# A change to a kernel

A Trainium2 kernel in raw Bass. Each change is traced through the code before it is run; then its result is given, and at the end why.

## The inputs

From the reference program:

~~~python
kernel_name = 'mk_decoder_postln_d1_seqx_r4_e0d5b6'
~~~

The reference program's inputs, by name, type and shape:

~~~text
x: float32 [2, 1024, 256]
ctx_1024: float32 [2, 77, 256]
mask_BxSxS2_ik1: int32 [2, 1024, 77]
L0_attn_Wq: float32 [256, 256]
L0_attn_Wk: float32 [256, 256]
L0_attn_Wv: float32 [256, 256]
L0_xattn_Wq: float32 [256, 256]
L0_xattn_bq: float32 [256]
L0_xattn_Wk: float32 [256, 256]
L0_xattn_bk: float32 [256]
L0_xattn_Wv: float32 [256, 256]
L0_xattn_bv: float32 [256]
L0_xattn_Wo: float32 [256, 256]
L0_xattn_bo: float32 [256]
L0_ffn_Wg: float32 [256, 8]
L0_ffn_bg: float32 [8]
L0_ffn_W1: float32 [8, 256, 512]
L0_ffn_b1: float32 [8, 512]
L0_ffn_W2: float32 [8, 512, 256]
L0_ffn_b2: float32 [8, 256]
L0_ffn_gamma: float32 [256]
L0_ffn_beta: float32 [256]
~~~

## The kernel

This version passes the check below. Parts that the changes do not touch are left out, as marked.

~~~python
from contextlib import ExitStack
import concourse.bass as bass
from concourse import mybir
ALU = mybir.AluOpType
ACT = mybir.ActivationFunctionType
AX_X = mybir.AxisListType.X
F32 = mybir.dt.float32
BF16 = mybir.dt.bfloat16
I32 = mybir.dt.int32
U32 = mybir.dt.uint32
P = 128
B, S, D = 2, 1024, 256
H, HD = 16, 16
SC = 77
NE, F = 8, 512
NT = B * S // P
C2 = D // P
TG = B * S // 512
GH = 4
NG = H // GH
NGRP = B * NG
KT = S // P
UNITS = 2 * NGRP
STEPS = KT * GH
VW = 32
PR = 8
EPS = 1e-5
INV4 = 0.25
MASKED = -4.0e9
NO_CAP = 3.0e38
SR = 4
FAR = 3
HALF = H // 2
VC = -(-HALF * SC // P)
VROWS = [min(P, HALF * SC - c * P) for c in range(VC)]
TURNS = [[(h, c) for c in range(VC - 1)] for h in range(2)] + [[(h, VC - 1) for h in range(2)]]
V_RUNS = []
# ... lines 38 to 42 left out
        V_RUNS.append((_h, _s, _n, _r // P, _r % P))
        _s += _n
MAXROW = 96
KROWS = 98
AHEAD = 6
Q_BLOCKS = ((0, 0, 3), (48, 0, 2), (80, 0, 1))
K_BLOCKS = ((0, 0, 1), (16, 0, 1), (32, 0, 1), (48, 1, 1), (64, 1, 1), (80, 2, 1))
EC = 17
MASK_STEPS = 9
SOON = 13
LATE = 6
LOADS = len(Q_BLOCKS) + len(K_BLOCKS)
FC = F // P
def build(nc, t):
    with ExitStack() as ctx:
        def sb(name, shape, dt=F32):
            return ctx.enter_context(nc.sbuf_tensor(name, shape, dt))
        def sem(name):
            return ctx.enter_context(nc.semaphore(name))
        bank = [ctx.enter_context(nc.psum_tensor(f"bank{i}", [P, 512], F32)) for i in range(4, 8)]
        quad = ctx.enter_context(nc.psum_tensor("quad", [P, 4, 512], F32))
        bank = [quad[:, i, :] for i in range(4)] + [b[:, :] for b in bank]
        scratch = {w: nc.dram_tensor(f"{w}_parts", (2 * B, 3, HD, 2 * GH * S), BF16, kind="Internal").ap()
                   for w in "qk"}
        ident = sb("ident", [P, P])
        ident16 = sb("ident16", [P, P], BF16)
        block8 = sb("block8", [P, 8])
        iota8 = sb("iota8", [P, NE])
        w_in = {n: sb(n, [P, C2, D]) for n in ("wq", "wk", "wv", "cwq", "cwk", "cwv", "cwo")}
        xres = sb("xres", [P, NT, D])
        attn = sb("attn", [P, 4, 4, 4, GH * HD])
        acc = attn[:, :, :, :, :].rearrange("p a k q c -> p (a k q c)").rearrange("p (n d) -> p n d", d=D)
# ... lines 75 to 82 left out
        maski = cap[:, :, :].bitcast(I32)
        power = sb("power", [P, NT])
        rows = {n: sb(f"{n}_row", [P, D]) for n in ("cbv", "cbo", "gamma", "beta")}
        cbq, cbk = sb("cbq", [P, 2]), sb("cbk", [P, 2])
        wg = sb("wg", [P, C2, NE])
        bg = sb("bg", [P, NE])
        b1 = sb("b1", [P, NE, FC])
        one = sb("one", [P, 1])
        b1e = sb("b1e", [P, 2, FC])
        b2d = sb("b2d", [P, 4, D])
        credit = sb("credit", [P, 8])
        first = ctx.enter_context(ExitStack())
        def sb1(name, shape, dt=F32):
            return first.enter_context(nc.sbuf_tensor(name, shape, dt))
        xT = sb1("xT", [P, C2, B * S])
        parts = sb1("parts", [P, 3, 3, 512], BF16)
        rest = sb1("rest", [P, 2, 512])
        stacks = [(sb1(f"qstack{i}", [P, 2, GH, 512], BF16), sb1(f"kstack{i}", [P, GH, S], BF16)) for i in (1, 0)][::-1]
        qstack, kstack = zip(*stacks)
# ... lines 102 to 113 left out
        w2 = [[sb(f"w2_{i}{j}", [P, FC, D], BF16) for j in "hl"] for i in range(2)]
        x1 = sb("x1", [P, 4, D])
        x2T = sb("x2T", [P, C2, B * S])
        x2h = sb("x2h", [P, C2, B * S], BF16)
        x2l = sb("x2l", [P, C2, B * S], BF16)
        logits = sb("logits", [P, NT, NE])
        top = sb("top", [P, NT, 8])
        topi = sb("topi", [P, NT, 8], U32)
        topf = sb("topf", [P, NT, 8])
        gw = sb("gw", [P, NT, 4])
        pick = sb("pick", [P, 2, NT, NE])
        gates = sb("gates", [P, NT, NE])
        gT = sb("gT", [P, P])
        second = ctx.enter_context(ExitStack())
        def sb2(name, shape, dt=F32):
            return second.enter_context(nc.sbuf_tensor(name, shape, dt))
        x1T = sb2("x1T", [P, C2, 512])
        q2T = sb2("q2T", [P, 2, 512])
        sc2 = sb2("sc2", [P, SR, H, SC])
        max2 = sb2("max2", [P, SR, H])
        sum2 = sb2("sum2", [P, SR, H])
        inv2 = sb2("inv2", [P, SR, H])
# ... lines 136 to 160 left out
        v2_placed, v2_zeroed = sem("v2_placed"), sem("v2_zeroed")
        q2_ready, q2_done = sem("q2_ready"), sem("q2_done")
        s2_ready, s2_taken, s2_max, s2_shifted, p2_exp = map(sem, ("s2_ready", "s2_taken", "s2_max", "s2_shifted", "p2_exp"))
        s2_summed, s2_recip, p2_done, p2_turned, pT_done = map(sem, ("s2_summed", "s2_recip", "p2_done", "p2_turned", "pT_done"))
        o2_ready, o2T_done = sem("o2_ready"), sem("o2T_done")
        y2_ready, y2_done = sem("y2_ready"), sem("y2_done")
        x2_done, x2_turned, x2T_done, x2h_done, x2l_done = map(sem, ("x2_done", "x2_turned", "x2T_done", "x2h_done", "x2l_done"))
        logits_ready, gap_done, gap_exp, stat_done, mom_done = map(sem, ("logits_ready", "gap_done", "gap_exp", "stat_done", "mom_done"))
        pool_chain, xb_done = sem("pool_chain"), sem("xb_done")
        logits_taken = sem("logits_taken")
        gates_done, gates_turned, gT_done, bias_ready, acc_set = map(sem, ("gates_done", "gates_turned", "gT_done", "bias_ready", "acc_set"))
        w_fetched = [sem("w1_fetched"), sem("w2_fetched")]
        out_done = sem("out_done")
        w_split = sem("w_split")
        h_ready, hid_done, hh_done, hl_done = map(sem, ("h_ready", "hid_done", "hh_done", "hl_done"))
        e_ready, e_added = sem("e_ready"), sem("e_added")
        block = ctx.enter_context(nc.Block())
        ORDER = [(0, 0), (0, 1), (1, 0), (0, 2), (1, 1), (0, 3), (1, 2), (1, 3)]
        MOMENTS = [o for o in ORDER if o[1] < TG - 1]
        EARLY = [(0, p) for p in range(16)] + [(1, p) for p in range(AHEAD)]
        EARLY = [EARLY[2 * i:2 * i + 2] for i in range(8)] + [[e] for e in EARLY[16:20]] + [EARLY[20:]]
        X1_BANK, Q2_BANK = [0, 6, 6, 6], [2, 6, 6, 6]
        DIVIDED = ((1,), (1, 2), (), (1,))
        START2 = (2, 3, 5)
        LOGITS_BANK = [0, 1, 2, 4]
        NORM2 = (5, 8, 12)
        QK_JOBS, V_JOBS = 4 * TG, 2 * TG
        QK_BANK = [4 + n % 2 for n in range(QK_JOBS)]
        V_BANK = [6 + m % 2 for m in range(V_JOBS)]
        def unit_slot(k):
            return (k // 2) % 2
        @block.sync
        def _(sp):
            sp.dma_start(w_in["wq"][:, :, :], t["wqT"].rearrange("(c p) n -> p c n", p=P)).then_inc(w_loaded[0], 16)
            for g in range(TG):
                sp.dma_start(xT[:, :, g * 512:(g + 1) * 512],
                             t["xT"].rearrange("(c p) n -> p c n", p=P)[:, :, g * 512:(g + 1) * 512]).then_inc(xT_loaded[g], 16)
                if g == 0:
                    for i, n in enumerate(("wk", "wv")):
                        sp.dma_start(w_in[n][:, :, :], t[n + "T"].rearrange("(c p) n -> p c n", p=P)).then_inc(w_loaded[i + 1], 16)
                    sp.dma_start(ident[:, :], t["ident"]).then_inc(loaded["const_loaded"], 16)
            def load_late():
                late = [(w_in[n][:, :, :], t[n].rearrange("(c p) n -> p c n", p=P)) for n in ("cwq", "cwo")]
                late += [(b2d[:, :, :], t["b2d"]), (b1[:, :, :], t["b1"].rearrange("e (c p) -> p e c", p=P)),
                         (maski, t["mask"].rearrange("(n p) s -> p n s", p=P)),
                         (xres[:, :, :], t["x"].rearrange("(n p) d -> p n d", p=P))]
                assert len(late) == LATE
                with nc.allow_non_contiguous_dma(reason="the small bias of the experts goes over the partitions"):
                    for dst, src in late:
                        sp.dma_start(dst, src).then_inc(loaded["late_loaded"], 16)
            def store_parts(n):
                g, job = n // 4, n % 4
                w, half, b = "qk"[job // 2], job % 2, g // 2
                sp.wait_ge(parts_done, n + 1)
                for part in range(3):
                    layout = {"q": "d (h j s) -> h j d s", "k": "d (j h s) -> h j d s"}[w]
                    dst = scratch[w][b * 2 + half, part, :, :].rearrange(layout, h=2, s=512)[g % 2]
                    sp.dma_start(dst, parts[:, n % 3, part, :]).then_inc(parts_stored[n % 3], 16)
            def load_group(pair, slot):
                for row, part, n in Q_BLOCKS:
                    src = scratch["q"][bass.ds(pair, 1), part:part + n, :, :].rearrange("o r d (h g s) -> g (o r d) h s", h=2, g=2)[slot]
                    sp.dma_start(qstack[slot][row:row + n * HD, :, :, :].rearrange("p h j s -> p h (j s)"), src).then_inc(stack_loaded[slot], 16)
                for row, part, n in K_BLOCKS:
                    src = scratch["k"][bass.ds(pair, 1), part:part + n, :, :].rearrange("o r d (g s) -> g (o r d) s", g=2)[slot]
                    sp.dma_start(kstack[slot][row:row + n * HD, :, :].rearrange("p j s -> p (j s)"), src).then_inc(stack_loaded[slot], 16)
                sp.dma_start(vslot[slot][:, :, :, :].rearrange("p k j c -> p (k j c)"),
                             v_all[:, bass.ds(pair * 2 + slot, 1), :, :, :].rearrange("p o k j c -> p (o k j c)")).then_inc(vslot_loaded[slot], 16)
            def load_negmax(rows_done, k1):
                slot, half = unit_slot(k1), k1 % 2
                sp.wait_ge(neg_rows, rows_done)
                for part in range(2):
                    sp.dma_start(qstack[slot][MAXROW + part:MAXROW + part + 1, half, :, :],
                                 negrows[part * 16:part * 16 + 16, k1 % 2, :]).then_inc(neg_loaded, 16)
# ... lines 234 to 253 left out
            def sp_unit(it, k, last):
                u = it * 4 + k
                if not (last and k == 3):
                    load_negmax(u + 2, k + 1)
                if k % 2 == 1 and not last:
                    sp.wait_ge(probs_used, u * STEPS + (STEPS + PR))
                    load_group(it + 1, unit_slot(k))
            def fetch_expert(e):
                sp.dma_start(w1raw[:, :, :], t["w1"][bass.ds(e, 1), :, :].rearrange("o (c p) f -> p (o c) f", p=P)).then_inc(w_fetched[0], 16)
                sp.dma_start(w2raw[:, :, :], t["w2"][bass.ds(e, 1), :, :].rearrange("o (c p) f -> p (o c) f", p=P)).then_inc(w_fetched[1], 16)
            load_late()
            fetch_expert(0)
# ... lines 266 to 277 left out
            for n in range(NT):
                sp.wait_ge(out_done, n + 1)
                sp.dma_start(out_v[:, n, :], acc[:, n, :]).then_inc(out_stored, 16)
            sp.wait_ge(out_stored, 16 * NT)
        @block.tensor
        def _(pe):
# ... lines 284 to 316 left out
            def max_pair(u, k, p, halves=(0, 1)):
                slot, half, j, qt = unit_slot(k), k % 2, p // 4, p % 4
                if 0 in halves:
                    pe.wait_ge(max_taken, u * 16 + p + 1)
                q = qstack[slot][0:MAXROW, half, j, qt * P:qt * P + P]
                for e in halves:
                    mm = pe.matmul(bank[2 * (p % 2) + e], q, kstack[slot][0:MAXROW, j, e * 512:e * 512 + 512],
                                   start=True, stop=True)
                if e == 1:
                    mm.then_inc(max_ready, 1)
            def turn_negmax(u, k, first=False):
                if first:
                    pe.wait_ge(v_done, V_JOBS - 2)
                else:
                    pe.wait_ge(o_normed, u)
                pe.wait_ge(neg_parts, u + 1)
                pe.transpose(bank[7].bitcast(BF16)[0:32, 0:P], negparts[:, k % 2, :], ident16[:, :]).then_inc(neg_turned, 1)
            def scores(u, k, i):
                slot, half, kt, j = unit_slot(k), k % 2, i // 4, i % 4
                pe.wait_ge(probs_ready, u * STEPS + i + 1)
                mm = pe.matmul(bank[4 + i % 2], kstack[slot][0:KROWS, j, kt * P:kt * P + P],
                               qstack[slot][0:KROWS, half, j, :], start=True, stop=True)
                mm.then_inc(scores_ready, 1)
                return mm
            def values(u, k, i):
                slot, kt, j = unit_slot(k), i // 4, i % 4
                pe.wait_ge(probs_ready, u * STEPS + i + 3)
                pe.matmul(bank[6][32 * j:32 * j + VW, :], vslot[slot][:, kt, j, :], probs[:, i % PR, :],
                          start=(kt == 0), stop=(kt == KT - 1), skip_group_check=True).then_inc(probs_used, 1)
# ... lines 346 to 364 left out
            def next_pairs():
                for u, p in slices.pop(0):
                    if (u, p) == (1, 0):
                        turn_negmax(0, 0, first=True)
                    max_pair(u, u, p)
# ... lines 370 to 376 left out
            def turn_x1(g):
                pe.wait_ge(x1_done, g * 4 + 4)
                if g == 0:
                    pe.wait_ge(max_taken, UNITS * 16 + 2)
                elif g == 1:
                    pe.wait_ge(o_normed, UNITS + 1)
                elif g > 1:
                    pe.wait_ge(y2_done, g * 4 - 4)
                for c in range(C2):
                    for i in range(4):
                        tr = pe.transpose(bank[X1_BANK[g] + c][:, i * P:i * P + P], x1[:, i, c * P:c * P + P], ident[:, :])
                    tr.then_inc(x1_turned, 1)
            def project_q2(g, half):
                if half == 0:
                    pe.wait_ge(x1T_done, g * 2 + 2)
                for c in range(C2):
                    mm = pe.matmul(bank[Q2_BANK[g] + half], w_in["cwq"][:, c, half * P:half * P + P], x1T[:, c, :], start=(c == 0), stop=(c == C2 - 1))
                mm.then_inc(q2_ready, 1)
# ... lines 395 to 407 left out
            def turn_probs(n, between):
                pe.wait_ge(p2_done, n + 1)
                for j, chunks in enumerate(TURNS):
                    m = 3 * n + j
                    if m >= 2:
                        pe.wait_ge(pT_done, m - 1)
                    for k, (half, c) in enumerate(chunks):
                        flat = sc2[:, n % SR, half * HALF:(half + 1) * HALF, :].rearrange("p h s -> p (h s)")
                        tr = pe.transpose(bank[4 + m % 2][0:VROWS[c], k * P:k * P + P], flat[:, c * P:c * P + VROWS[c]], ident[:, :])
                    tr.then_inc(p2_turned, 1)
                    if j:
                        between(j - 1)
# ... lines 420 to 431 left out
            def project_o2(g):
                pe.wait_ge(o2T_done, g * 2 + 2)
                for i in range(4):
                    for c in range(C2):
                        mm = pe.matmul(bank[6 + i // 2][:, (i % 2) * D:(i % 2 + 1) * D], o2T[:, c, i * P:i * P + P], w_in["cwo"][:, c, :],
                                       start=(c == 0), stop=(c == C2 - 1))
                    mm.then_inc(y2_ready, 1)
            def turn_x2(g):
                pe.wait_ge(x2_done, g * 4 + 4)
                if g:
                    pe.wait_ge(x2l_done, g * 2)
                else:
                    pe.wait_ge(y2_done, 4 * (TG - 1))
                for c in range(C2):
                    for i in range(4):
                        tr = pe.transpose(bank[6 + c][:, i * P:i * P + P], xres[:, 4 * g + i, c * P:c * P + P], ident[:, :])
                    tr.then_inc(x2_turned, 1)
            def logits2(g):
                pe.wait_ge(x2T_done, 2 * g + 2)
                pe.wait_ge(s2_taken, NT)
                for i in range(4):
                    for c in range(C2):
                        mm = pe.matmul(bank[LOGITS_BANK[g]][:, i * NE:(i + 1) * NE], x2T[:, c, (4 * g + i) * P:(4 * g + i + 1) * P], wg[:, c, :],
                                       start=(c == 0), stop=(c == C2 - 1))
                mm.then_inc(logits_ready, 1)
            pairs = [(1, p) for p in range(AHEAD, 16)] + [(2, p) for p in range(AHEAD - 1)]
            when = [pairs[2 * m:2 * m + 2] for m in range(KT)]
            SPREAD = (1, 2, 1)
            TURN = 6
            def unit(it, k, last):
                u = it * 4 + k
                def ahead(i):
                    if i < STEPS:
                        scores(u, k, i)
                    elif not (last and k == 3):
                        if i == STEPS:
                            pe.wait_ge(neg_loaded, u * 32 + 64)
                        scores(u + 1, k + 1, i - STEPS)
                def pair(a, p, halves=(0, 1)):
                    if last and k + a > 3:
                        return
                    if (a, p) == (2, 0) and k % 2 == 0 and 0 in halves:
                        n_load = it + 1 + (1 if k + 2 > 3 else 0)
                        pe.wait_ge(stack_loaded[unit_slot(k + 2)], n_load * 16 * LOADS)
                    max_pair(u + a, k + a, p, halves)
                def heads(m):
                    if m == 0:
                        if k % 2 == 0:
                            pe.wait_ge(vslot_loaded[unit_slot(k)], 16 * (it + 1))
                        pe.wait_ge(o_copied, u + 1)
                    for j in range(GH):
                        values(u, k, GH * m + j)
# ... lines 484 to 515 left out
                for qt in range(4):
                    tr = pe.transpose(bank[7][:, qt * P:qt * P + P], outT[:, qt * P:qt * P + P], ident[:, :])
                tr.then_inc(o_turned, 1)
            with pe.Fori(0, 3) as it:
                for k in range(4):
# ... lines 521 to 526 left out
                def next_scores(half):
                    if n + FAR < NT:
                        scores2(n + FAR, half)
# ... lines 530 to 544 left out
            def hidden(e, eo, g):
                n = (e * 2 + eo) * TG + g
                if g == 0:
                    pe.wait_ge(w_split, (e * 2 + eo) * 5 + 5)
                (wh, wl), tok = w1[eo], slice(g * 512, g * 512 + 512)
                for fc in range(FC):
                    pe.wait_ge(hid_done, n * FC + fc + 1)
                    terms = [(w, x, c) for c in range(C2) for w, x in ((wh, x2h), (wh, x2l), (wl, x2h))]
                    for k, (w, x, c) in enumerate(terms):
                        mm = pe.matmul(bank[fc], w[:, c, fc * P:fc * P + P], x[:, c, tok], start=(k == 0), stop=(k == len(terms) - 1))
                    mm.then_inc(h_ready, 1)
            def output(e, eo, g):
                n = (e * 2 + eo) * TG + g
                wh, wl = w2[eo]
                pe.wait_ge(hl_done, n * FC + 2 * FC)
                for i in range(4):
                    pe.wait_ge(e_added, n * 4 + i + 1)
                    terms = [(a, w, fc) for fc in range(FC) for a, w in ((hh, wh), (hl, wh), (hh, wl))]
                    for k, (a, w, fc) in enumerate(terms):
                        mm = pe.matmul(bank[4 + i][:, 0:D], a[:, g % 2, fc, i * P:i * P + P], w[:, fc, :], start=(k == 0), stop=(k == len(terms) - 1))
                    mm.then_inc(e_ready, 1)
            def expert_pair(e, last):
                for k in range(2 * TG):
                    if k < 2 * TG - 1:
                        hidden(e, (k + 1) // TG, (k + 1) % TG)
                    elif not last:
                        hidden(e + 1, 0, 0)
                    output(e, k // TG, k % TG)
            pe.wait_ge(logits_taken, TG - 1)
            hidden(0, 0, 0)
            pe.wait_ge(y2_done, NT)
            turn_x2(TG - 1)
            logits2(TG - 1)
            pe.wait_ge(x2l_done, 2 * TG)
            pe.wait_ge(gates_done, 1)
            pe.transpose(bank[5][:, 0:P], gates[:, :, :].rearrange("p n e -> p (n e)"), ident[:, :]).then_inc(gates_turned, 1)
            pe.wait_ge(gT_done, 1)
            for n in range(NT):
                q, row = n // 2, n // 4 * 32
                if n % 2 == 0 and q >= 4:
                    pe.wait_ge(acc_set, q - 3)
                mm = pe.matmul(bank[4 + q % 4][:, (n % 2) * D:(n % 2 + 1) * D], gT[row:row + 32, :], b2d[row:row + 32, n % 4, :], start=True, stop=True)
                if n % 2:
                    mm.then_inc(bias_ready, 1)
            pe.wait_ge(acc_set, NT // 2)
            with pe.Fori(0, NE // 2 - 1) as e:
                expert_pair(e, False)
            expert_pair(NE // 2 - 1, True)
        @block.vector
        def _(dve):
            def split(n):
                hi, mid, low = (parts[:, n % 3, i, :] for i in range(3))
                dve.wait_ge(hi_done, n + 1)
                dve.tensor_tensor(rest[:, n % 2, :], bank[QK_BANK[n]], hi, ALU.subtract).then_inc(rest_done, 1)
                dve.wait_ge(rest_done, n + 1)
                dve.tensor_copy(mid, rest[:, n % 2, :]).then_inc(mid_done, 1)
                dve.wait_ge(mid_done, n + 1)
                dve.tensor_tensor(low, rest[:, n % 2, :], mid, ALU.subtract).then_inc(parts_done, 1)
            for n in range(QK_JOBS - 4):
                split(n)
            dve.wait_ge(cross_ready, 2)
            dve.tensor_tensor(v2[:, :, :], bank[7][0:SC, :].rearrange("p (b d) -> p b d", b=B),
                              rows["cbv"][0:SC, :].rearrange("p (o d) -> p o d", o=1).to_broadcast([SC, B, D]), ALU.add).then_inc(v2_done, 1)
            def reduce_max(u, k, p):
                dve.wait_ge(max_ready, u * 16 + p + 1)
                dve.tensor_reduce(rowmax[:, k % 2, p:p + 1], quad[:, 2 * (p % 2):2 * (p % 2) + 2, :].rearrange("p a n -> p (a n)"),
                                  AX_X, ALU.max).then_inc(max_taken, 1)
            def negate(u, k):
                m, hi, low = rowmax[:, k % 2, :], negparts[:, k % 2, 0:16], negparts[:, k % 2, 16:32]
                dve.wait_ge(max_taken, u * 16 + 18)
                dve.tensor_scalar(hi, m, -1.0, None, ALU.mult).then_inc(neg_hi, 1)
                dve.wait_ge(neg_hi, u + 1)
                dve.scalar_tensor_tensor(low, m, -1.0, hi, ALU.mult, ALU.subtract).then_inc(neg_parts, 1)
                dve.wait_ge(neg_turned, u + 1)
                dve.tensor_copy(negrows[:, k % 2, :], bank[7].bitcast(BF16)[0:32, 0:P]).then_inc(neg_rows, 1)
# ... lines 620 to 626 left out
            links = [0]
            def mark(ins):
                ins.then_inc(chain, 1)
                links[0] += 1
                return links[0]
            def link(ins):
                dve.wait_ge(chain, mark(ins))
            roots = [0]
            MEAN, VAR, RSTD, T0, T1, ROOT = range(6)
            def start_moments(lo, hi):
                row = [lnv[:, i, lo:hi] for i in range(8)]
                me, ve, mo, vo = (stats[:, lo:hi, i] for i in (1, 2, 4, 5))
                dve.tensor_tensor(row[T1], ve, vo, ALU.add).then_inc(chain, 1)
                dve.tensor_tensor(row[MEAN], me, mo, ALU.add).then_inc(chain, 1)
                links[0] += 2
                link(dve.tensor_tensor(row[T0], me, mo, ALU.subtract))
                dve.tensor_scalar(row[MEAN], row[MEAN], 0.5, None, ALU.mult).then_inc(chain, 1)
                dve.tensor_tensor(row[T0], row[T0], row[T0], ALU.mult).then_inc(chain, 1)
                links[0] += 2
                link(dve.tensor_scalar(row[T1], row[T1], 1.0 / D, EPS, ALU.mult, ALU.add))
                dve.scalar_tensor_tensor(row[VAR], row[T0], 0.25, row[T1], ALU.mult, ALU.add).then_inc(root_wanted, 1)
            def root_moments(lo, hi):
                row = [lnv[:, i, lo:hi] for i in range(8)]
                roots[0] += 1
                dve.wait_ge(root_done, roots[0])
                link(dve.tensor_tensor(row[T0], row[ROOT], row[ROOT], ALU.mult))
                link(dve.scalar_tensor_tensor(row[T0], row[T0], -0.5, row[VAR], ALU.mult, ALU.mult))
                link(dve.scalar_tensor_tensor(row[RSTD], row[T0], 1.5, row[ROOT], ALU.add, ALU.mult))
            def moments(lo, hi):
                start_moments(lo, hi)
                root_moments(lo, hi)
            def add_attention(tiles):
                marks = {}
                for n in list(tiles) + [None]:
                    if n is not None:
                        b, h, q = n // 8, n // 4 % 2, n % 4
                        xv = xres[:, n, :].rearrange("p (g f c) -> p g f c", g=2, f=2)
                        marks[n] = mark(dve.tensor_tensor(xv, xv, attn_v[:, b, h, q], ALU.add))
                    for m in [m for m in marks if n is None or m < n]:
                        dve.wait_ge(chain, marks.pop(m))
                        bn = dve.bn_stats(stats[:, m, :], xres[:, m, :])
                return bn
            attn_v = attn[:, :, :, :, :].rearrange("p (b g) (f h) q c -> p b h q g f c", b=B, h=2)
            def norm_tile(out, n, src=xres):
                return dve.tensor_scalar(out, src[:, bass.ds(n, 1), :].rearrange("p o d -> p (o d)"),
                                         lnv[:, MEAN, bass.ds(n, 1)], lnv[:, RSTD, bass.ds(n, 1)], ALU.subtract, ALU.mult)
            def norm_x1(g):
                if g:
                    dve.wait_ge(x1_turned, g * 2)
                    dve.wait_ge(x1b_done, 4 * g)
                for i in range(4):
                    n = g * 4 + i
                    dve.tensor_scalar(x1[:, i, :], xres[:, n, :], lnv[:, MEAN, n:n + 1], lnv[:, RSTD, n:n + 1],
                                      ALU.subtract, ALU.mult).then_inc(x1_done, 1)
            def take(n):
                dve.wait_ge(s2_ready, n + 1)
                if n >= SR:
                    dve.wait_ge(p2_turned, 3 * (n - SR) + 3)
                dve.tensor_tensor(sc2[:, n % SR, :, :].rearrange("p (e h) s -> p e h s", e=4),
                                  quad[:, :, 0:4 * SC].rearrange("p e (h s) -> p e h s", s=SC),
                                  cap[:, n:n + 1, :].rearrange("p o (u s) -> p o u s", u=1).to_broadcast([P, 4, 4, SC]),
                                  ALU.min).then_inc(s2_taken, 1)
                dve.wait_ge(s2_taken, n + 1)
                dve.tensor_reduce(max2[:, n % SR, :], sc2[:, n % SR, :, :], AX_X, ALU.max).then_inc(s2_max, 1)
            def sum_probs(n):
                dve.wait_ge(p2_exp, n + 1)
                dve.tensor_reduce(sum2[:, n % SR, :], sc2[:, n % SR, :, :], AX_X, ALU.add).then_inc(s2_summed, 1)
                dve.wait_ge(s2_summed, n + 1)
                dve.reciprocal(inv2[:, n % SR, :], sum2[:, n % SR, :]).then_inc(s2_recip, 1)
            def residual2(g):
                dve.wait_ge(x1b_done, 4 * g + 4)
                for i in range(5):
                    n = 4 * g + i
                    if i < 4:
                        dve.wait_ge(y2_ready, (n | 1) + 1)
                        dve.tensor_tensor(xres[:, n, :], bank[6 + i // 2][:, (i % 2) * D:(i % 2 + 1) * D], xres[:, n, :], ALU.add).then_inc(y2_done, 1)
                    if i:
                        dve.wait_ge(y2_done, n)
                        bn = dve.bn_stats(stats[:, n - 1, :], xres[:, n - 1, :])
                return bn
            def norm_x2(g):
                for n in range(4 * g, 4 * g + 4):
                    dve.tensor_scalar(xres[:, n, :], xres[:, n, :], lnv[:, MEAN, n:n + 1], lnv[:, RSTD, n:n + 1],
                                      ALU.subtract, ALU.mult).then_inc(x2_done, 1)
# ... lines 711 to 722 left out
            def low_x2(g, c):
                dve.wait_ge(x2h_done, g * 2 + c + 1)
                dve.tensor_tensor(x2l[:, c, g * 512:g * 512 + 512], bank[6 + c], x2h[:, c, g * 512:g * 512 + 512],
                                  ALU.subtract).then_inc(x2l_done, 1)
            def unit(it, k, last):
                u = it * 4 + k
# ... lines 729 to 801 left out
            top_two(TG - 1)
            dve.tensor_tensor(gw[:, :, 0], top[:, :, 1], top[:, :, 0], ALU.subtract).then_inc(gap_done, 1)
            link(dve.tensor_copy(topf[:, :, :], topi[:, :, :]))
            for j in range(2):
                eq = dve.tensor_tensor(pick[:, j, :, :], iota8[:, :].rearrange("p (o e) -> p o e", o=1).to_broadcast([P, NT, NE]),
                                       topf[:, :, j:j + 1].to_broadcast([P, NT, NE]), ALU.is_equal)
            dve.wait_ge(gap_exp, 1)
            link(dve.tensor_scalar(gw[:, :, 3], gw[:, :, 1], 1.0, None, ALU.add))
            link(dve.reciprocal(gw[:, :, 2], gw[:, :, 3]))
            link(dve.tensor_tensor(gw[:, :, 3], gw[:, :, 1], gw[:, :, 2], ALU.mult))
            for j in range(2):
                pk = dve.tensor_tensor(pick[:, j, :, :], pick[:, j, :, :], gw[:, :, 2 + j:3 + j].to_broadcast([P, NT, NE]), ALU.mult)
            link(pk)
            dve.tensor_tensor(gates[:, :, :], pick[:, 0, :, :], pick[:, 1, :, :], ALU.add).then_inc(gates_done, 1)
            dve.wait_ge(gates_turned, 1)
            dve.tensor_copy(gT[:, :], bank[5][:, 0:P]).then_inc(gT_done, 1)
            def split_hidden(e, eo, g):
                n = (e * 2 + eo) * TG + g
                for fc in range(FC):
                    m = n * FC + fc
                    dve.wait_ge(hid_done, m + FC + 1)
                    if fc == 0:
                        dve.wait_ge(e_ready, n * 4 + (EC - 4))
                    dve.tensor_copy(hh[:, g % 2, fc, :], hid[:, fc, :]).then_inc(hh_done, 1)
                    dve.wait_ge(hh_done, m + 1)
                    dve.tensor_tensor(hl[:, g % 2, fc, :], hid[:, fc, :], hh[:, g % 2, fc, :], ALU.subtract).then_inc(hl_done, 1)
            def add_expert(e, eo, g):
                n = (e * 2 + eo) * TG + g
                for i in range(4):
                    dve.wait_ge(e_ready, n * 4 + (i + 1 + EC))
                    if i == 0:
                        dve.wait_ge(e_added, n * 4 + 4)
                    dve.scalar_tensor_tensor(acc[:, g * 4 + i, :], bank[4 + i][:, 0:D],
                                             gates[:, g * 4 + i, bass.ds(e * 2 + eo, 1)], acc[:, g * 4 + i, :],
                                             ALU.mult, ALU.add).then_inc(e_added, 1)
            def expert_pair(e, last):
                for k in range(2 * TG):
                    if k < 2 * TG - 1:
                        split_hidden(e, (k + 1) // TG, (k + 1) % TG)
                    elif not last:
                        split_hidden(e + 1, 0, 0)
                    add_expert(e, k // TG, k % TG)
                    if last and k >= TG:
                        finish(k - TG)
            def group_stats(g):
                for n in range(4 * g, 4 * g + 4):
                    bn = dve.bn_stats(stats[:, n, :], acc[:, n, :])
                    bn.then_inc(stat_done, 1)
                return bn
            def await_moments(k, g):
                if g < TG - 1:
                    dve.wait_ge(mom_done, MOMENTS.index((k, g)) + 1)
                else:
                    dve.wait_ge(stat_done, 4 * ORDER.index((k, g)) + 4)
                    moments(4 * g, 4 * g + 4)
            def first_norm(g):
                await_moments(0, g)
                if g == 0:
                    dve.wait_ge(xb_done, 1)
                tiles = range(4 * g, 4 * g + 4)
                for n in tiles:
                    ins = dve.scalar_tensor_tensor(acc[:, n, :], acc[:, n, :], lnv[:, MEAN, n:n + 1], rows["gamma"][:, :], ALU.subtract, ALU.mult)
                link(ins)
                for n in tiles:
                    ins = dve.scalar_tensor_tensor(acc[:, n, :], acc[:, n, :], lnv[:, RSTD, n:n + 1], xres[:, n, :], ALU.mult, ALU.add)
                link(ins)
                group_stats(g)
            def last_norm(g):
                await_moments(1, g)
                for n in range(4 * g, 4 * g + 4):
                    dve.tensor_scalar(acc[:, n, :], acc[:, n, :], lnv[:, MEAN, n:n + 1], lnv[:, RSTD, n:n + 1],
                                      ALU.subtract, ALU.mult).then_inc(out_done, 1)
            def finish(g):
                dve.wait_ge(e_added, 4 * (NE - 1) * TG + 4 * g + 8)
                group_stats(g)
                if g:
                    first_norm(g - 1)
                if g > 1:
                    last_norm(g - 2)
            for q in range(NT // 2):
                dve.wait_ge(bias_ready, q + 1)
                dve.tensor_tensor(acc[:, 2 * q:2 * q + 2, :], bank[4 + q % 4].rearrange("p (n d) -> p n d", d=D),
                                  xres[:, 2 * q:2 * q + 2, :], ALU.add).then_inc(acc_set, 1)
            split_hidden(0, 0, 0)
            dve.wait_ge(acc_set, NT // 2)
            with dve.Fori(0, NE // 2 - 1) as e:
                expert_pair(e, False)
            expert_pair(NE // 2 - 1, True)
            first_norm(TG - 1)
            for g in range(TG - 2, TG):
                last_norm(g)
        @block.scalar
        def _(act):
            def high(n):
                act.wait_ge(qk_ready, n + 1)
                if n >= 3:
                    act.wait_ge(parts_stored[n % 3], 48 * (n // 3))
                act.activation(parts[:, n % 3, 0, :], bank[QK_BANK[n]], ACT.Copy).then_inc(hi_done, 1)
            def keep_values(m):
                act.wait_ge(v_ready, m + 1)
                g, pair = m // 2, m % 2
                for i in range(2):
                    tile = 4 * g + 2 * pair + i
                    b, kt = tile // KT, tile % KT
                    cp = act.activation(v_all[:, b * NG:(b + 1) * NG, kt, :, 0:HD],
                                        bank[V_BANK[m]][:, i * D:(i + 1) * D].rearrange("p (g j d) -> p g j d", g=NG, d=HD), ACT.Copy)
                cp.then_inc(v_done, 1)
            soon = [(w_in[n][:, :, :], t[n].rearrange("(c p) n -> p c n", p=P)) for n in ("cwk", "cwv")]
            soon += [(ctxT[:, :, :], t["ctxT"].rearrange("(c p) n -> p c n", p=P)),
                     (block8[:, :], t["block8"]), (iota8[:, :], t["iota8"]),
                     (cbq[:, :], t["cbq"].rearrange("(h p) -> p h", p=P)), (cbk[:, :], t["cbk"].rearrange("(h p) -> p h", p=P)),
                     (wg[:, :, :], t["wg"].rearrange("(c p) n -> p c n", p=P)),
                     (bg[:, :], t["bg"].rearrange("(o n) -> o n", o=1).to_broadcast([P, NE]))]
            soon += [(rows[n][:, :], t[n].rearrange("(o n) -> o n", o=1).to_broadcast([P, D])) for n in ("cbv", "cbo", "gamma", "beta")]
            assert len(soon) == SOON
            with nc.allow_non_contiguous_dma(reason="small bias vectors go over the partitions"):
                for dst, src in soon:
                    act.dma_start(dst, src).then_inc(loaded["soon_loaded"], 16)
            act.wait_ge(v_zeroed, 2)
# ... lines 921 to 930 left out
            def exps(u, k, i):
                n = u * STEPS + i
                act.wait_ge(scores_ready, n + 1)
                act.wait_ge(probs_used, n + 1)
                act.activation(probs[:, i % PR, :], bank[4 + i % 2], ACT.Exp, scale=INV4).then_inc(probs_ready, 1)
            def exp2(n):
                act.wait_ge(s2_shifted, n + 1)
                act.activation(sc2[:, n % SR, :, :], sc2[:, n % SR, :, :], ACT.Exp, scale=INV4).then_inc(p2_exp, 1)
            def keep_turned(n):
                g, i = n // 4, n % 4
                if i == 0 and g:
                    act.wait_ge(o2_ready, 2 * g)
                for j, chunks in enumerate(TURNS):
                    m = 3 * n + j
                    act.wait_ge(p2_turned, m + 1)
                    (half, c), k = chunks[0], len(chunks)
                    rows_ = VROWS[c]
                    dst = pT[0:rows_, half, c:c + k, i * P:i * P + P] if j < 2 else pT[0:rows_, :, c, i * P:i * P + P]
                    act.activation(dst, bank[4 + m % 2][0:rows_, 0:k * P].rearrange("p (k q) -> p k q", q=P), ACT.Copy).then_inc(pT_done, 1)
            def keep_x1T(g):
                for c in range(C2):
                    act.wait_ge(x1_turned, g * 2 + c + 1)
                    if g:
                        act.wait_ge(q2_ready, g * 2)
                    act.activation(x1T[:, c, :], bank[X1_BANK[g] + c], ACT.Copy).then_inc(x1T_done, 1)
            def keep_q2(g):
                for half in range(2):
                    act.wait_ge(q2_ready, g * 2 + half + 1)
                    if g:
                        act.wait_ge(s2_ready, g * 4)
                    act.activation(q2T[:, half, :], bank[Q2_BANK[g] + half], ACT.Identity, bias=cbq[:, half:half + 1]).then_inc(q2_done, 1)
            def keep_o2(g):
                for half in range(2):
                    act.wait_ge(o2_ready, g * 2 + half + 1)
                    if g:
                        act.wait_ge(y2_ready, g * 4)
                    act.activation(o2T[:, half, :], bank[6 + half], ACT.Copy).then_inc(o2T_done, 1)
            def keep_x2(g):
                for c in range(C2):
                    act.wait_ge(x2_turned, 2 * g + c + 1)
                    act.activation(x2T[:, c, g * 512:g * 512 + 512], bank[6 + c], ACT.Copy).then_inc(x2T_done, 1)
                    act.activation(x2h[:, c, g * 512:g * 512 + 512], bank[6 + c], ACT.Copy).then_inc(x2h_done, 1)
# ... lines 973 to 1011 left out
            def relu(e, eo, g):
                n = (e * 2 + eo) * TG + g
                for fc in range(FC):
                    m = n * FC + fc
                    act.wait_ge(h_ready, m + 1)
                    act.wait_ge(hl_done, m + 1)
                    if g == 0 and fc == 0:
                        act.wait_ge(w_split, (e * 2 + eo) * 5 + 5)
                    act.activation(hid[:, fc, :], bank[fc], ACT.Relu, bias=b1e[:, eo, fc:fc + 1]).then_inc(hid_done, 1)
# ... lines 1021 to 1033 left out
        def _(pool):
# ... lines 1035 to 1047 left out
            pool.wait_ge(loaded["const_loaded"], 16)
            pool.tensor_copy(ident16[:, :], ident[:, :]).then_inc(ones_set, 1)
            for i, (s_, k_) in enumerate(((o_copied, 1), (o_turned, 1), (o_normed, 1),
                           (hid_done, FC),
# ... lines 1052 to 1056 left out
            count = [0]
            def step(ins):
                ins.then_inc(mask_step, 1)
                count[0] += 1
                pool.wait_ge(mask_step, count[0])
# ... lines 1062 to 1075 left out
            def split_weights(e, eo):
                m = e * 2 + eo
                pool.wait_ge(e_ready, m * 16 + (EC - 16))
                for k, (raw, w) in enumerate(((w1raw, w1), (w2raw, w2))):
                    pool.wait_ge(w_fetched[k], m * 16 + 16)
                    pool.tensor_tensor(w[eo][0][:, :, :], raw[:, :, :], one[:, :].rearrange("p (a b) -> p a b", a=1).to_broadcast(list(raw.shape)), ALU.mult).then_inc(w_split, 1)
                    if k == 0:
                        pool.tensor_copy(b1e[:, eo, :].rearrange("p (o c) -> p o c", o=1), b1[:, bass.ds(m, 1), :]).then_inc(w_split, 1)
                    pool.wait_ge(w_split, m * 5 + (2, 4)[k])
                    pool.tensor_tensor(w[eo][1][:, :, :], raw[:, :, :], w[eo][0][:, :, :], ALU.subtract).then_inc(w_split, 1)
            split_weights(0, 0)
            def root(k, lo, hi):
                pool.wait_ge(root_wanted, k)
                pool.tensor_tensor(lnv[:, 5, lo:hi], lnv[:, 1, lo:hi], power[:, lo:hi], ALU.pow).then_inc(root_done, 1)
            def add_bias2(n):
                pool.wait_ge(x1_done, n // 4 * 4 + 4)
                pool.tensor_tensor(xres[:, n, :], x1[:, n % 4, :], rows["cbo"][:, :], ALU.add).then_inc(x1b_done, 1)
            def over_heads(v):
                return v.rearrange("p (h o) -> p h o", o=1).to_broadcast([P, H, SC])
            def shift(n):
                pool.wait_ge(s2_max, n + 1)
                sc = sc2[:, n % SR, :, :]
                pool.tensor_tensor(sc, sc, over_heads(max2[:, n % SR, :]), ALU.subtract).then_inc(s2_shifted, 1)
            def divide(n):
                pool.wait_ge(s2_recip, n + 1)
                sc = sc2[:, n % SR, :, :]
                pool.tensor_tensor(sc, sc, over_heads(inv2[:, n % SR, :]), ALU.mult).then_inc(p2_done, 1)
# ... lines 1103 to 1125 left out
            split_weights(0, 1)
            pool.wait_ge(acc_set, NT // 2)
            pool.tensor_tensor(xres[:, :, :], xres[:, :, :], rows["beta"][:, :].rearrange("p (o d) -> p o d", o=1).to_broadcast([P, NT, D]),
                               ALU.add).then_inc(xb_done, 1)
            with pool.Fori(1, NE // 2) as e:
                for eo in range(2):
                    split_weights(e, eo)
            links = [0]
            def link(ins):
                ins.then_inc(pool_chain, 1)
                links[0] += 1
                pool.wait_ge(pool_chain, links[0])
# ... lines 1138 to 1158 left out
                moments(k, g)
            root(8, NT - 4, NT)
def kernel(**inputs):
    import numpy as np
    import concourse.bacc as bacc
    from concourse.bass_utils import run_bass_kernel_spmd as run
    x = np.ascontiguousarray(inputs["x"]).reshape(B * S, D)
    def a(name):
        return np.ascontiguousarray(inputs[name])
    b2d = np.zeros((P, 4, D), np.float32)
    for n in range(NT):
        b2d[n * NE:(n + 1) * NE, n % 4] = a("L0_ffn_b2")
    arrays = {
        "ctxT": np.ascontiguousarray(a("ctx_1024").reshape(B * SC, D).T), "mask": a("mask_BxSxS2_ik1").reshape(B * S, SC),
        "cwq": a("L0_xattn_Wq"), "cwk": a("L0_xattn_Wk"), "cwv": a("L0_xattn_Wv"), "cwo": a("L0_xattn_Wo"),
        "cbq": a("L0_xattn_bq"), "cbk": a("L0_xattn_bk"), "cbv": a("L0_xattn_bv"), "cbo": a("L0_xattn_bo"),
        "wg": a("L0_ffn_Wg"), "bg": a("L0_ffn_bg"), "w1": a("L0_ffn_W1"), "b1": a("L0_ffn_b1"),
        "w2": a("L0_ffn_W2"), "b2d": b2d, "gamma": a("L0_ffn_gamma"), "beta": a("L0_ffn_beta"),
        "x": x, "xT": np.ascontiguousarray(x.T),
        "wqT": np.ascontiguousarray(np.asarray(inputs["L0_attn_Wq"]).T),
        "wkT": np.ascontiguousarray(np.asarray(inputs["L0_attn_Wk"]).T),
        "wvT": np.ascontiguousarray(np.asarray(inputs["L0_attn_Wv"]).T),
        "ident": np.eye(P, dtype=np.float32),
        "block8": np.repeat(np.eye(8, dtype=np.float32), HD, axis=0),
        "iota8": np.tile(np.arange(NE, dtype=np.float32), (P, 1)),
    }
    nc = bacc.Bacc("TRN2", target_bir_lowering=False, num_devices=1)
    t = {n: nc.dram_tensor(f"in_{n}", a.shape, mybir.dt.from_np(a.dtype), kind="ExternalInput").ap() for n, a in arrays.items()}
    t["out"] = nc.dram_tensor("out_y", (B * S, D), F32, kind="ExternalOutput").ap()
# ... lines 1188 to 1191 left out
~~~

## The check

Each version is built for the chip and then run in the instruction-level simulator with its race detector on. The run must end, and the outputs must be finite and agree with the reference within bounds. A version can fail by a data race, a semaphore race, a deadlock, NaN or inf, wrong values, a read of memory that it has not written, or a refusal by the build. The simulator fills memory that was never written with NaN and refuses most reads of bytes that still belong to an earlier tile.

## Change 1, to the kernel above

~~~diff
--- before.py
+++ after.py
@@ -49,7 +49,7 @@
 K_BLOCKS = ((0, 0, 1), (16, 0, 1), (32, 0, 1), (48, 1, 1), (64, 1, 1), (80, 2, 1))
 EC = 17
 MASK_STEPS = 9
-SOON = 13
+SOON = 14
 LATE = 6
 LOADS = len(Q_BLOCKS) + len(K_BLOCKS)
 FC = F // P
@@ -89,7 +89,11 @@
         b1 = sb("b1", [P, NE, FC])
         one = sb("one", [P, 1])
         b1e = sb("b1e", [P, 2, FC])
-        b2d = sb("b2d", [P, 4, D])
+        b2r = sb("b2r", [P, D])
+        b2parts = sb("b2parts", [P, 2, D])
+        b2s = sb("b2s", [P, D], BF16)
+        part_of = sb("part_of", [P, 2])
+        gstack = sb("gstack", [P, NT, 32], BF16)
         credit = sb("credit", [P, 8])
         first = ctx.enter_context(ExitStack())
         def sb1(name, shape, dt=F32):
@@ -123,7 +127,7 @@
         gw = sb("gw", [P, NT, 4])
         pick = sb("pick", [P, 2, NT, NE])
         gates = sb("gates", [P, NT, NE])
-        gT = sb("gT", [P, P])
+        gT = sb("gT", [P, 4, P], BF16)
         second = ctx.enter_context(ExitStack())
         def sb2(name, shape, dt=F32):
             return second.enter_context(nc.sbuf_tensor(name, shape, dt))
@@ -167,7 +171,7 @@
         x2_done, x2_turned, x2T_done, x2h_done, x2l_done = map(sem, ("x2_done", "x2_turned", "x2T_done", "x2h_done", "x2l_done"))
         logits_ready, gap_done, gap_exp, stat_done, mom_done = map(sem, ("logits_ready", "gap_done", "gap_exp", "stat_done", "mom_done"))
         pool_chain, xb_done = sem("pool_chain"), sem("xb_done")
-        logits_taken = sem("logits_taken")
+        logits_taken, b2_split = sem("logits_taken"), sem("b2_split")
         gates_done, gates_turned, gT_done, bias_ready, acc_set = map(sem, ("gates_done", "gates_turned", "gT_done", "bias_ready", "acc_set"))
         w_fetched = [sem("w1_fetched"), sem("w2_fetched")]
         out_done = sem("out_done")
@@ -201,7 +205,7 @@
                     sp.dma_start(ident[:, :], t["ident"]).then_inc(loaded["const_loaded"], 16)
             def load_late():
                 late = [(w_in[n][:, :, :], t[n].rearrange("(c p) n -> p c n", p=P)) for n in ("cwq", "cwo")]
-                late += [(b2d[:, :, :], t["b2d"]), (b1[:, :, :], t["b1"].rearrange("e (c p) -> p e c", p=P)),
+                late += [(b2r[:, :], t["b2r"]), (b1[:, :, :], t["b1"].rearrange("e (c p) -> p e c", p=P)),
                          (maski, t["mask"].rearrange("(n p) s -> p n s", p=P)),
                          (xres[:, :, :], t["x"].rearrange("(n p) d -> p n d", p=P))]
                 assert len(late) == LATE
@@ -577,13 +581,16 @@
             logits2(TG - 1)
             pe.wait_ge(x2l_done, 2 * TG)
             pe.wait_ge(gates_done, 1)
-            pe.transpose(bank[5][:, 0:P], gates[:, :, :].rearrange("p n e -> p (n e)"), ident[:, :]).then_inc(gates_turned, 1)
+            for g in range(TG):
+                tr = pe.transpose(bank[5].bitcast(BF16)[:, g * P:(g + 1) * P], gstack[:, 4 * g:4 * g + 4, :].rearrange("p n e -> p (n e)"), ident16[:, :])
+            tr.then_inc(gates_turned, 1)
             pe.wait_ge(gT_done, 1)
+            pe.wait_ge(b2_split, 6)
             for n in range(NT):
-                q, row = n // 2, n // 4 * 32
+                q, row = n // 2, n % 4 * 32
                 if n % 2 == 0 and q >= 4:
                     pe.wait_ge(acc_set, q - 3)
-                mm = pe.matmul(bank[4 + q % 4][:, (n % 2) * D:(n % 2 + 1) * D], gT[row:row + 32, :], b2d[row:row + 32, n % 4, :], start=True, stop=True)
+                mm = pe.matmul(bank[4 + q % 4][:, (n % 2) * D:(n % 2 + 1) * D], gT[row:row + 32, n // 4, :], b2s[row:row + 32, :], start=True, stop=True)
                 if n % 2:
                     mm.then_inc(bias_ready, 1)
             pe.wait_ge(acc_set, NT // 2)
@@ -812,9 +819,12 @@
             for j in range(2):
                 pk = dve.tensor_tensor(pick[:, j, :, :], pick[:, j, :, :], gw[:, :, 2 + j:3 + j].to_broadcast([P, NT, NE]), ALU.mult)
             link(pk)
-            dve.tensor_tensor(gates[:, :, :], pick[:, 0, :, :], pick[:, 1, :, :], ALU.add).then_inc(gates_done, 1)
+            link(dve.tensor_tensor(gates[:, :, :], pick[:, 0, :, :], pick[:, 1, :, :], ALU.add))
+            dve.tensor_copy(gstack[:, :, 2 * NE:3 * NE], gates[:, :, :])
+            link(dve.tensor_copy(gstack[:, :, 0:NE], gates[:, :, :]))
+            dve.tensor_tensor(gstack[:, :, NE:2 * NE], gates[:, :, :], gstack[:, :, 0:NE], ALU.subtract).then_inc(gates_done, 1)
             dve.wait_ge(gates_turned, 1)
-            dve.tensor_copy(gT[:, :], bank[5][:, 0:P]).then_inc(gT_done, 1)
+            dve.tensor_copy(gT[:, :, :].rearrange("p g q -> p (g q)"), bank[5].bitcast(BF16)[:, 0:4 * P]).then_inc(gT_done, 1)
             def split_hidden(e, eo, g):
                 n = (e * 2 + eo) * TG + g
                 for fc in range(FC):
@@ -908,7 +918,7 @@
                 cp.then_inc(v_done, 1)
             soon = [(w_in[n][:, :, :], t[n].rearrange("(c p) n -> p c n", p=P)) for n in ("cwk", "cwv")]
             soon += [(ctxT[:, :, :], t["ctxT"].rearrange("(c p) n -> p c n", p=P)),
-                     (block8[:, :], t["block8"]), (iota8[:, :], t["iota8"]),
+                     (block8[:, :], t["block8"]), (part_of[:, :], t["part_of"]), (iota8[:, :], t["iota8"]),
                      (cbq[:, :], t["cbq"].rearrange("(h p) -> p h", p=P)), (cbk[:, :], t["cbk"].rearrange("(h p) -> p h", p=P)),
                      (wg[:, :, :], t["wg"].rearrange("(c p) n -> p c n", p=P)),
                      (bg[:, :], t["bg"].rearrange("(o n) -> o n", o=1).to_broadcast([P, NE]))]
@@ -1084,6 +1094,18 @@
                     pool.wait_ge(w_split, m * 5 + (2, 4)[k])
                     pool.tensor_tensor(w[eo][1][:, :, :], raw[:, :, :], w[eo][0][:, :, :], ALU.subtract).then_inc(w_split, 1)
             split_weights(0, 0)
+            def split(ins):
+                ins.then_inc(b2_split, 1)
+                parts_of_b2[0] += 1
+                pool.wait_ge(b2_split, parts_of_b2[0])
+            parts_of_b2 = [0]
+            high, low = b2parts[:, 0, :], b2parts[:, 1, :]
+            split(pool.memset(gstack[:, :, 3 * NE:32], 0.0))
+            split(pool.tensor_tensor(b2s[:, :], b2r[:, :], one[:, :].to_broadcast([P, D]), ALU.mult))
+            split(pool.tensor_tensor(low, b2r[:, :], b2s[:, :], ALU.subtract))
+            split(pool.tensor_tensor(low, low, part_of[:, 1:2].to_broadcast([P, D]), ALU.mult))
+            split(pool.tensor_tensor(high, b2s[:, :], part_of[:, 0:1].to_broadcast([P, D]), ALU.mult))
+            split(pool.tensor_tensor(b2s[:, :], high, low, ALU.add))
             def root(k, lo, hi):
                 pool.wait_ge(root_wanted, k)
                 pool.tensor_tensor(lnv[:, 5, lo:hi], lnv[:, 1, lo:hi], power[:, lo:hi], ALU.pow).then_inc(root_done, 1)
@@ -1165,15 +1187,19 @@
     x = np.ascontiguousarray(inputs["x"]).reshape(B * S, D)
     def a(name):
         return np.ascontiguousarray(inputs[name])
-    b2d = np.zeros((P, 4, D), np.float32)
-    for n in range(NT):
-        b2d[n * NE:(n + 1) * NE, n % 4] = a("L0_ffn_b2")
+    b2r = np.zeros((4, 4, NE, D), np.float32)
+    b2r[:, :3] = a("L0_ffn_b2")
+    b2r = b2r.reshape(P, D)
+    part_of = np.zeros((4, 4, NE, 2), np.float32)
+    part_of[:, :2, :, 0] = 1
+    part_of[:, 2, :, 1] = 1
+    part_of = part_of.reshape(P, 2)
     arrays = {
         "ctxT": np.ascontiguousarray(a("ctx_1024").reshape(B * SC, D).T), "mask": a("mask_BxSxS2_ik1").reshape(B * S, SC),
         "cwq": a("L0_xattn_Wq"), "cwk": a("L0_xattn_Wk"), "cwv": a("L0_xattn_Wv"), "cwo": a("L0_xattn_Wo"),
         "cbq": a("L0_xattn_bq"), "cbk": a("L0_xattn_bk"), "cbv": a("L0_xattn_bv"), "cbo": a("L0_xattn_bo"),
         "wg": a("L0_ffn_Wg"), "bg": a("L0_ffn_bg"), "w1": a("L0_ffn_W1"), "b1": a("L0_ffn_b1"),
-        "w2": a("L0_ffn_W2"), "b2d": b2d, "gamma": a("L0_ffn_gamma"), "beta": a("L0_ffn_beta"),
+        "w2": a("L0_ffn_W2"), "b2r": b2r, "part_of": part_of, "gamma": a("L0_ffn_gamma"), "beta": a("L0_ffn_beta"),
         "x": x, "xT": np.ascontiguousarray(x.T),
         "wqT": np.ascontiguousarray(np.asarray(inputs["L0_attn_Wq"]).T),
         "wkT": np.ascontiguousarray(np.asarray(inputs["L0_attn_Wk"]).T),
~~~

### Trace

1. Hunks in order.
- `SOON` 13 to 14.
- SBUF: `b2d` (4096 B per partition) goes; `b2r`, `b2parts`, `b2s`, `part_of`, `gstack` arrive. `gT` becomes `[P, 4, P]` BF16.
- New semaphore `b2_split`.
- SP loads `b2r` in place of `b2d`, so `late` keeps 6 entries.
- PE: one fp32 transpose becomes four BF16 transposes into bank 5. A wait `b2_split >= 6` is added. The bias matmuls take `row = n % 4 * 32` in place of `n // 4 * 32`, with operands `gT[row:row+32, n // 4, :]` and `b2s`.
- DVE: `gates` is linked, three writes of `gstack` follow, and `gT` is copied as BF16.
- ACT: loads `part_of`.
- Pool: a six-step `split` chain.
- Host: builds `b2r` and `part_of`.

2. DMA counts. `soon` holds 2 weights, `ctxT`, `block8`, `part_of`, `iota8`, `cbq`, `cbk`, `wg`, `bg` and 4 rows, which makes 14, and `assert len(soon) == SOON` holds. `late` is cwq, cwo, b2r, b1, mask, x: 6. Space: removed 4096 + 512 B; added 1024 + 2048 + 512 + 8 + 1024 + 1024 = 5640 B. Growth is about 1 KiB and the total cannot be formed.

3. Host values. `b2r[:, :3]` has shape (4, 3, 8, 256) and takes b2 of (8, 256) by broadcast. Row 32i + 8part + e holds b2[e] for part 0..2 and 0 for part 3. `part_of[:, 0]` is 1 for parts 0 and 1, and `part_of[:, 1]` is 1 for part 2. After Pool, `b2s` holds hi, hi, lo, 0 in each 32-row block.

4. `gstack` columns. 0:8 is hi(gates), 8:16 is gates - hi, 16:24 is hi again, 24:32 is zero from the memset. The sum over 32 rows is ghi·bhi + glo·bhi + ghi·blo, the usual three-term product. Row 32(n%4) of transpose g = n//4 holds tile n. For n = 0: row 0, g 0. For n = 7: row 96, g 1. For n = 15: row 96, g 3. The indices are right and the precision loss is tiny.

5. Are all `gstack` bytes in place before the transpose? DVE writes 16:24 without an increment, then 0:8 under `link`, then 8:16 with `gates_done`. The Trainium skill's TensorE page describes the Vector queue as strict FIFO, and the `link` wait comes after both copies were issued. The subtract reads 0:8 after `link` and `gates` after its own `link`. The memset is the first Pool step, but PE reads `gstack` before its wait `b2_split >= 6`. Is the zero block ordered before the transposes, then? The memset runs right after `split_weights(0, 0)`, and Pool waits on it. Pool's later `shift` and `divide` feed `p2_done`, which PE awaits in `turn_probs` for every tile, long before the gates. That orders it.

6. Pool chain. `parts_of_b2` is set before the first call of `split`, so the closure finds it. Each step waits for 1, 2, ..., 6, and only Pool increments, so the values are deterministic. `b2s` is read in step 3 and again in step 5, then written in step 6 after both. `low` is rewritten in place. All operands are in SBUF, and the mix of F32 and BF16 matches the subtract in `split_weights`. PE's 6 equals the total.

7. Inputs of the chain. `b2r` rides `late_loaded`, as does `b1`, which `split_weights(0, 0)` already reads just before. `part_of` rides `soon_loaded`. Does Pool wait on that before step 4? No printed Pool line shows such a wait. Lines 1035-1047, 1052-1056 and 1062-1075 are left out, so this stays open and carries no finding.

8. Transposes. `bank[5].bitcast(BF16)[:, g*P:(g+1)*P]` ends at element 512 of 1024, inside one bank. Output and input are both BF16, the count is even and the start aligned, so each element lands at its own address. The four use the full 128 rows. DVE reads bank 5 after `gates_turned`, which sits on the last transpose. Matmuls complete in order on PE. The bank's earlier use is ended by the same waits as before. The copy writes 512 elements to `gT` of 4 × 128.

9. Bias matmuls, by hand. The output is bank 4 + q % 4, columns (n % 2)·256.
- Before: n = 0 row 0 bank 4; n = 1 row 0 bank 4; n = 2, 3 row 0 bank 5; n = 4, 5 row 32 bank 6; n = 6, 7 row 32 bank 7. n = 8 waits `acc_set >= 1` before going back to bank 4. Every bank held one row group at a time.
- After: n = 0 row 0 bank 4 columns 0:256; n = 1 row 32 bank 4 columns 256:512; n = 2 row 64 bank 5; n = 3 row 96 bank 5; n = 14 row 64 and n = 15 row 96, both bank 7.
Each pair sharing a bank now sits on two different row tiles.

10. Does anything separate n = 0 from n = 1? The wait in that loop is only under `n % 2 == 0 and q >= 4`, and `bias_ready` is incremented after the odd one. Nothing lies between the two. K is 32 rows, so the operands start at partitions 0 and 32 and occupy row groups 0 and 1. The skill's TensorE page has matmuls on distinct row groups running together, with starts about 4 ns apart. Its PSUM page says different row tiles may not access one PSUM bank at the same time, that software must order them, and that such a pair in one bank × quadrant raises the collision error at 4 or more fp32 columns. Here M = 128, so all four quadrants are shared, with 256 columns each. Disjoint columns do not help, since the rule goes by bank. Completion in program order does not help either, since the writes overlap in time.

11. Could `start=True` on n = 1 harm n = 0? It clears bits, not data, and n = 0 is a finished single-matmul group. Values would stand if the writes were serial.

12. Remaining places. `acc_set` counts are unchanged. `gates` is read by `add_expert` on DVE after its `link`. The DVE wait on `gates_turned` and the PE wait on `gT_done` form no cycle, and `b2_split` depends on neither.

13. Weighing. Arithmetic, counts, deadlock and shapes close. Two things remain: the unordered pair of row tiles in one bank, met at n = 0 and n = 1 and repeated for all eight pairs, and the unseen wait for `part_of`. The first rests on printed lines. Both would be an unordered access. The forecast is a PSUM bank conflict at the first bias pair, with doubt over whether the check models overlap between row tiles.

Verdict before the run: it fails with a data race (chance of passing: 42 in 100).

### Result

The version failed with a data race.

~~~text
PsumBankConflict: PSUM bank conflict (core 0): PE WRITE(bank4) and the earlier PE WRITE(bank4) both use PSUM bank 0, partitions 0-31, and nothing orders them: the earlier instruction is PE instruction #2125 and engine PE is only synchronized with PE instructions through #2124. PSUM collision: two Tensor Engine matmuls from different row tiles (stationary operands at SBUF partitions 0 and 32, tiling mode 32x128) write the same PSUM bank quadrant (partitions 0-127 and 0-127) without ordering. The PE array runs different row tiles of one tiling mode concurrently; on trn2 this is NRT error 1004 (PSUM_COLLISION) at 4 or more fp32 columns per matmul and silently wrong sums at 1-2 columns.
Prior Instruction I-2998 :  PE Matmult wait:S[b2_split]>=6 out=[dt.float32@bank4_set:[[512, 128], [1, 256]]] in=[dt.bfloat16@b2s_set:[[256, 32], [1, 256]], dt.bfloat16@gT_set:[[512, 32], [1, 128]]] start_tensor_calc=True stop_tensor_calc=True tile_size=(32, 128) tile_position=(0, 0) 
Current Instruction I-2999 :  PE Matmult out=[dt.float32@bank4_set+256:[[512, 128], [1, 256]]] in=[dt.bfloat16@b2s_set+8192:[[256, 32], [1, 256]], dt.bfloat16@gT_set+16384:[[512, 32], [1, 128]]] start_tensor_calc=True stop_tensor_calc=True tile_size=(32, 128) tile_position=(32, 0)  update:S[bias_ready]++1
~~~

## Trying a fix

Steps 9 and 10 found it. I-2998 is n = 0 at `tile_position=(0, 0)` and I-2999 is n = 1 at `(32, 0)`. Both write bank4, and nothing orders #2125 before its successor. Each odd matmul must wait for its even partner's completion.

~~~diff
--- before.py
+++ after.py
@@ -591,7 +591,8 @@
                 if n % 2 == 0 and q >= 4:
                     pe.wait_ge(acc_set, q - 3)
+                if n % 2:
+                    pe.wait_ge(bias_ready, n)
                 mm = pe.matmul(bank[4 + q % 4][:, (n % 2) * D:(n % 2 + 1) * D], gT[row:row + 32, n // 4, :], b2s[row:row + 32, :], start=True, stop=True)
-                if n % 2:
-                    mm.then_inc(bias_ready, 1)
+                mm.then_inc(bias_ready, 1)
             pe.wait_ge(acc_set, NT // 2)
             with pe.Fori(0, NE // 2 - 1) as e:
@@ -890,5 +891,5 @@
                     last_norm(g - 2)
             for q in range(NT // 2):
-                dve.wait_ge(bias_ready, q + 1)
+                dve.wait_ge(bias_ready, 2 * q + 2)
                 dve.tensor_tensor(acc[:, 2 * q:2 * q + 2, :], bank[4 + q % 4].rearrange("p (n d) -> p n d", d=D),
                                   xres[:, 2 * q:2 * q + 2, :], ALU.add).then_inc(acc_set, 1)
~~~

Every bias matmul now increments `bias_ready`, so n = 1 waits for 1, n = 3 for 3, up to n = 15 for 15. DVE waits for 2, 4, ..., 16, the end of each pair. Reuse of a bank from n = 8 on is already ordered by `acc_set`. The new risks are a left-out wait on `bias_ready`, whose count would now be off, and a value fault that the first one hid. Both look unlikely. Chance of passing: 90 in 100.

The patched version passed the check.

The run confirms that a wait on `bias_ready` between the two matmuls of each pair orders their writes; the patched version was not run on a chip. The patch cures the fault and keeps the BF16 operands and row layout of the change. It gives up the overlap of the two row tiles in a pair. The pass also shows that the new counts agree: sixteen increments, with DVE waiting for 2 up to 16.

## Why change 1 failed

The rule is the PSUM page's in the Trainium skill: two TensorE writes from different row tiles of one tiling mode must not overlap in one bank and quadrant, and software must order them. Before the change, `n // 4 * 32` gave both tiles of a bank one row group, and reuse by another group waited on `acc_set`. A chip would be harmed: the page reports the collision error at this width.

The trace in hindsight. The forecast was right. Steps 9 and 10 decided it: they worked out the row tiles and found no wait between tiles 0 and 1. Step 5 rests on calls that are left out: that `divide` and `turn_probs` run for every tile is not printed. Step 7 likewise could not see a wait of Pool for `part_of` and said so. The patched version touches neither place and passes, so the checker finds no unordered access there. The doubt in step 13, whether the check models overlap between row tiles, is settled by the message: it does.

To carry over. When a change alters the start partition, the row count or the output bank of matmuls that use only part of the array's rows, list the row tile and PSUM bank of each matmul; writes from two different row tiles of one tiling mode to one bank and quadrant must be ordered, even at disjoint columns, and queue order alone does not do that.
